# PSUM bank assignment for the broadcast constants, the node-stage accumulator and the message-table products in a fused GNN kernel

A Trainium2 kernel in raw Bass, reviewed for correctness before it was run.

## The reference

~~~python
import numpy as np
import jax
import jax.numpy as jnp
def _softmax(x, axis=-1):
    return jax.nn.softmax(x, axis=axis)
def _gelu(x):
    return jax.nn.gelu(x, approximate=True)
def _silu(x):
    return jax.nn.silu(x)
def _sigmoid(x):
    return jax.nn.sigmoid(x)
def _layernorm(x, axis=-1, eps=1e-05):
    m = jnp.mean(x, axis=axis, keepdims=True)
    v = jnp.var(x, axis=axis, keepdims=True)
    return (x - m) / jnp.sqrt(v + eps)
def _scatter_add(tgt, idx, src, axis=0):
    return tgt.at[idx].add(src)
def _segment_sum(src, seg, n):
    return jax.ops.segment_sum(src, seg, n)
kernel_name = 'mk_gnn_resnorm_d2_gnn_r8_b2e21c'
def setup_inputs(seed: int=0):
    np.random.seed(seed)
    _w = jnp.asarray
    def _rec_inputs():
        import jax
        import jax.numpy as jnp
        _gk = jax.random.key(seed)
        x = -0.000202 + 1 * jax.random.normal(jax.random.fold_in(_gk, 1), (12500, 128), jnp.float32)
        _s = jax.random.randint(jax.random.fold_in(_gk, 2), (100000,), 0, 12500, jnp.int32)
        _d = jax.random.randint(jax.random.fold_in(_gk, 3), (100000,), 0, 12500, jnp.int32)
        _loop = jnp.arange(12500, dtype=jnp.int32)
        src = jnp.concatenate([_s, _d, _loop])
        dst = jnp.concatenate([_d, _s, _loop])
        _o = jnp.argsort(dst, stable=True)
        src = src[_o]
        dst = dst[_o]
        edge_type_8 = jax.random.randint(jax.random.fold_in(_gk, 13), (212500,), 0, 8, jnp.int32)
        edge_weight = jax.random.uniform(jax.random.fold_in(_gk, 14), (212500,), jnp.float32, 0.0, 1)
        return (x, src, dst, edge_type_8, edge_weight)
    x, src, dst, edge_type_8, edge_weight = _rec_inputs()
    def _L0_gnn_setup():
        import jax, jax.numpy as jnp
        import numpy as np
        N_NODES = 6250
        N_EDGES = 75000
        D_IN = 128
        D_OUT = 128
        key = jax.random.key(seed)
        k = jax.random.split(key, 6)
        node_feats = jax.random.normal(k[0], (N_NODES, D_IN), dtype=jnp.float32)
        edge_feats = jax.random.uniform(k[1], (N_EDGES,), dtype=jnp.float32)
        src = jax.random.randint(k[2], (N_EDGES,), 0, N_NODES, dtype=jnp.int32)
        dst = jax.random.randint(k[3], (N_EDGES,), 0, N_NODES, dtype=jnp.int32)
        W_msg = jax.random.normal(k[4], (D_IN, D_IN), dtype=jnp.float32) * (1.0 / np.sqrt(D_IN))
        b_msg = jnp.zeros((D_IN,), dtype=jnp.float32)
        W_out = jax.random.normal(k[5], (D_IN, D_OUT), dtype=jnp.float32) * (1.0 / np.sqrt(D_IN))
        b_out = jnp.zeros((D_OUT,), dtype=jnp.float32)
        return {'node_feats': node_feats, 'edge_feats': edge_feats, 'src': src, 'dst': dst, 'W_msg': W_msg, 'b_msg': b_msg, 'W_out': W_out, 'b_out': b_out}
    _L0_gnn_all = _L0_gnn_setup()
    _L0_gnn_in = {k: v for k, v in _L0_gnn_all.items() if k in ('W_msg', 'b_msg', 'W_out', 'b_out')}
    del _L0_gnn_all
    def _L1_gnn_setup():
        import jax, jax.numpy as jnp
        import numpy as np
        N_ENT = 12500
        def _rgcn_layer(x, W, SW, b, src, dst, rel):
            xt = jnp.einsum('nd,rde->rne', x, W)
            msg = xt[rel, src]
            agg = jax.ops.segment_sum(msg, dst, num_segments=x.shape[0])
            return jax.nn.relu(agg + x @ SW + b)
        key = jax.random.key(seed)
        ks = jax.random.split(key, 8)
        d, R, E = (128, 8, 75000)
        scale = 1.0 / np.sqrt(d)
        return {'entity_emb': jax.random.normal(ks[0], (N_ENT, d), dtype=jnp.float32), 'w1': jax.random.normal(ks[1], (R, d, d), dtype=jnp.float32) * scale, 'sl1': jax.random.normal(ks[2], (d, d), dtype=jnp.float32) * scale, 'b1': jnp.zeros((d,), dtype=jnp.float32), 'w2': jax.random.normal(ks[3], (R, d, d), dtype=jnp.float32) * scale, 'sl2': jax.random.normal(ks[4], (d, d), dtype=jnp.float32) * scale, 'b2': jnp.zeros((d,), dtype=jnp.float32), 'edge_index': jax.random.randint(ks[5], (2, E), 0, N_ENT, dtype=jnp.int64), 'edge_type': jax.random.randint(ks[6], (E,), 0, R, dtype=jnp.int64)}
    _L1_gnn_all = _L1_gnn_setup()
    _L1_gnn_in = {k: v for k, v in _L1_gnn_all.items() if k in ('w1', 'sl1', 'b1', 'w2', 'sl2', 'b2')}
    del _L1_gnn_all
    return {'x': x, 'src': src, 'dst': dst, 'edge_type_8': edge_type_8, 'edge_weight': edge_weight, 'L0_gnn_W_msg': _L0_gnn_in['W_msg'], 'L0_gnn_b_msg': _L0_gnn_in['b_msg'], 'L0_gnn_W_out': _L0_gnn_in['W_out'], 'L0_gnn_b_out': _L0_gnn_in['b_out'], 'L1_gnn_w1': _L1_gnn_in['w1'], 'L1_gnn_sl1': _L1_gnn_in['sl1'], 'L1_gnn_b1': _L1_gnn_in['b1'], 'L1_gnn_w2': _L1_gnn_in['w2'], 'L1_gnn_sl2': _L1_gnn_in['sl2'], 'L1_gnn_b2': _L1_gnn_in['b2']}
def reference(x, src, dst, edge_type_8, edge_weight, L0_gnn_W_msg, L0_gnn_b_msg, L0_gnn_W_out, L0_gnn_b_out, L1_gnn_w1, L1_gnn_sl1, L1_gnn_b1, L1_gnn_w2, L1_gnn_sl2, L1_gnn_b2):
    import jax
    import jax.numpy as jnp
    def _L0_gnn_ref(node_feats, edge_feats, src, dst, W_msg, b_msg, W_out, b_out):
        import jax, jax.numpy as jnp
        import numpy as np
        N_NODES = 6250
        N_EDGES = 75000
        D_IN = 128
        D_OUT = 128
        edge_in = node_feats[src] * edge_feats[:, None]
        msg = jax.nn.relu(edge_in @ W_msg + b_msg)
        agg = jax.ops.segment_sum(msg, dst, num_segments=node_feats.shape[0])
        return jax.nn.relu(agg @ W_out + b_out)
    def _L1_gnn_ref(entity_emb, w1, sl1, b1, w2, sl2, b2, edge_index, edge_type):
        import jax, jax.numpy as jnp
        import numpy as np
        N_ENT = 12500
        def _rgcn_layer(x, W, SW, b, src, dst, rel):
            xt = jnp.einsum('nd,rde->rne', x, W)
            msg = xt[rel, src]
            agg = jax.ops.segment_sum(msg, dst, num_segments=x.shape[0])
            return jax.nn.relu(agg + x @ SW + b)
        src, dst = (edge_index[0], edge_index[1])
        x = _rgcn_layer(entity_emb, w1, sl1, b1, src, dst, edge_type)
        x = _rgcn_layer(x, w2, sl2, b2, src, dst, edge_type)
        return x
    edge_index = jnp.stack([src, dst])
    x = _layernorm(x + _L0_gnn_ref(x, edge_weight, src, dst, L0_gnn_W_msg, L0_gnn_b_msg, L0_gnn_W_out, L0_gnn_b_out), axis=-1)
    x = _layernorm(x + _L1_gnn_ref(x, L1_gnn_w1, L1_gnn_sl1, L1_gnn_b1, L1_gnn_w2, L1_gnn_sl2, L1_gnn_b2, edge_index, edge_type_8), axis=-1)
    return x
_drawn_inputs = setup_inputs
def setup_inputs(seed=0):
    import zlib
    import numpy as np
    out = dict(_drawn_inputs(seed))
    spreads = {'L0_gnn_b_msg': (0.0, 0.1),
     'L0_gnn_b_out': (0.0, 0.1),
     'L1_gnn_b1': (0.0, 0.493),
     'L1_gnn_b2': (0.0, 0.8)}
    factors = {}
    for name, (base, spread) in spreads.items():
        noise = np.random.default_rng([zlib.crc32(name.encode()), seed]).standard_normal(out[name].shape)
        drawn = base * np.exp(spread * noise) if base else spread * noise
        out[name] = jnp.asarray(drawn.astype(out[name].dtype))
    for name, factor in factors.items():
        out[name] = (out[name] * factor).astype(out[name].dtype)
    return out
~~~

## The kernel before

This version failed with a data race:

~~~text
PsumBankConflict: PSUM bank conflict (core 0): DVE READ(bank2) and the earlier PE WRITE(bank2) both use PSUM bank 2, partitions 0-31, and nothing orders them: the earlier instruction is PE instruction #274 and engine DVE is only synchronized with PE instructions through #270. Two engines may not access one 2048-byte PSUM bank within the same 32-partition quadrant at the same time, reads included and whether or not their bytes overlap (here partitions 0-127 on PE and 0-127 on DVE): the bank is one single-ported RAM per partition and the hardware does not arbitrate. On trn2 the NEFF runs to completion and NRT reports TRAINIUM_NC_ERROR_TYPE_PSUM_COLLISION (NRT_EXEC_COMPLETED_WITH_ERR, code 1004), a colliding read can return corrupted data and a colliding Activation or DVE write is mostly dropped; measured for every pairing of a PE write, an Activation read or write and a DVE read or write in one block, clean across quadrants and across banks. Order the two with a semaphore wait, or put them on different banks. (neuron-cc's scheduler fences such pairs, in a pass concourse does not run; Tile serializes the accesses to each PSUM bank.)
Prior Instruction I-14081 :  PE Matmult out=[dt.float32@bank2_set:[[512, 128], [1, 128]]] in=[dt.float32@onehot_set+384:[[2048, 128], [1, 128]], dt.float32@rows_set+384:[[4096, 128], [1, 128]]] start_tensor_calc=False stop_tensor_calc=False tile_size=(128, 128) tile_position=(0, 0) 
[cut]
~~~

Parts that the change does not touch are left out, as marked.

~~~python
from contextlib import ExitStack
import concourse.bass as bass
from concourse import mybir
P = 128
F32 = mybir.dt.float32
I32 = mybir.dt.int32
ALU = mybir.AluOpType
ACT = mybir.ActivationFunctionType
AX = mybir.AxisListType.X
UNROLL = 4
TPG = 8
HALF = TPG // 2
GROUP = TPG * P
ROWS = 104
NO_NODE = float(1 << 20)
LN_EPS = 1e-5
class Block:
    def __init__(self, b, first, u):
        self.b = b
        self.n = b + first
        self.u = u % UNROLL
class At:
# ... lines 23 to 50 left out
def build(nc, x, src, dst, edge_type, edge_weight, W_msg, b_msg, W_out, b_out,
          w1, sl1, b1, w2, sl2, b2, out):
    N, D = x.shape
    E = src.shape[0]
    R = w1.shape[0]
    assert D == P
    BLOCKS = -(-N // P)
    NP = BLOCKS * P
    TAIL = N - (BLOCKS - 1) * P
    GROUPS = -(-(-(-E // GROUP)) // UNROLL) * UNROLL
    EXTRA = -(-BLOCKS // UNROLL) * UNROLL
    SLOTS = -(-(GROUPS + EXTRA) // ROWS) * ROWS
    CHUNKS = SLOTS // ROWS
    assert GROUPS == 2 * ROWS and UNROLL % 2 == 0
    LAG = -(-(GROUPS // 2 * P - N) // P) + 1
    RD = R * D
    H = RD // 2
    ctx = ExitStack()
    with ctx:
        def sb(name, shape, dt=F32):
            return ctx.enter_context(nc.sbuf_tensor(name, shape, dt))
        def sem(name):
            return ctx.enter_context(nc.semaphore(name))
        def ring_sems(name, n):
            return [sem(f"{name}{i}") for i in range(n)]
        msg_table = nc.dram_tensor("msg_table", (N, D), F32, kind="Internal").ap()
        rel_tables = [nc.dram_tensor(f"rel_table{i}", (NP * R, D), F32, kind="Internal").ap()
                      for i in range(2)]
        x1_dram = nc.dram_tensor("x1_dram", (NP, D), F32, kind="Internal").ap()
        agg = sb("agg", [P, NP + P])
        msg_index = sb("msg_index", [P, SLOTS, TPG], I32)
        rel_index = sb("rel_index", [P, SLOTS, TPG], I32)
        place = sb("place", [P, SLOTS, TPG])
        weight = sb("weight", [P, SLOTS, TPG])
        base_row = sb("base_row", [1, SLOTS], I32)
        unfit_sb = sb("unfit_sb", [1, 1], I32)
        ident = sb("ident", [P, P])
        columns = sb("columns", [P, P])
        ones = sb("ones", [P, P])
        eps = sb("eps", [P, 1])
        wm = sb("wm", [P, D])
        wo = sb("wo", [P, D])
        bo = sb("bo", [1, D])
        bm = sb("bm", [P, D])
        wr = [sb(f"wr{i}", [P, RD]) for i in range(2)]
        ws = [sb(f"ws{i}", [P, D]) for i in range(2)]
        br = [sb(f"br{i}", [P, 1]) for i in range(2)]
        index = sb("index", [P, UNROLL, TPG], I32)
        rows = sb("rows", [P, UNROLL, TPG, D])
        onehot = sb("onehot", [P, 2, TPG, P])
        xin = sb("xin", [P, UNROLL, D])
        sums = sb("sums", [P, 2, P])
        y = sb("y", [P, 2, D])
        stats = sb("stats", [P, 2, 6])
        mv = sb("mv", [P, 2, 2])
        std = sb("std", [P, 2, 1])
        rstd = sb("rstd", [P, 2, 1])
        normed = sb("normed", [P, UNROLL, D])
        feat = sb("feat", [P, 2, P])
        tab = sb("tab", [P, UNROLL, RD])
        raws = [[sb(f"raw{c}_{a}", [P, GROUP], F32 if a == "weight" else I32)
                 for a in ("src", "dst", "type", "weight")] for c in range(2)]
        raw = raws[0]
        flt = [sb(f"flt_{a}", [P, GROUP]) for a in ("src", "rel", "place")]
        low = sb("low", [ROWS, CHUNKS])
        beyond = sb("beyond", [ROWS, 2])
        least = sb("least", [ROWS, 2])
        early = sb("early", [ROWS, 2])
        before = sb("before", [P, P])
        quads = rows[0:ROWS, :, :, :].rearrange("p u t (n f) -> p (u t n) f", f=4)
        sorted_dram = nc.dram_tensor("sorted_edges", (SLOTS * GROUP, 4), F32,
                                     kind="Internal").ap()
        member = sb("member", [P, BLOCKS])
        fill = sb("fill", [P, BLOCKS])
        fill_int = sb("fill_int", [P, BLOCKS], I32)
        rank = sb("rank", [P, BLOCKS])
        slot = sb("slot", [P, 1], I32)
        slot_f = sb("slot_f", [P, 1])
        quad = sb("quad", [P, 4])
        bank = [ctx.enter_context(nc.psum_tensor(f"bank{i}", [P, 512], F32)) for i in range(8)]
        ps_tab = [bank[0], bank[1]]
        ps_edge = [bank[2], bank[3]]
        ps_a = [bank[4], bank[5]]
        ps_t = [bank[6], bank[7]]
        ps_columns = bank[2][:, 256:256 + P]
        ps_bm = bank[3][:, 256:256 + D]
        s_const = sem("s_const")
        s_w = sem("s_w")
        s_raw = [ring_sems(f"s_raw{c}", 4) for c in range(2)]
        class LayoutSems:
            def __init__(self, name):
                self.clear = sem(f"{name}_clear")
                self.dve = sem(f"{name}_dve")
                self.flt = sem(f"{name}_flt")
                self.tr = sem(f"{name}_tr")
                self.te = sem(f"{name}_te")
                self.low = sem(f"{name}_low")
                self.cnt = sem(f"{name}_cnt")
                self.flag = sem(f"{name}_flag")
        lay, lay2 = LayoutSems("lay"), LayoutSems("lay2")
        s_quads = sem("s_quads")
        s_part = sem("s_part")
        s_partuse = sem("s_partuse")
        s_blank = sem("s_blank")
        s_blanked = sem("s_blanked")
        s_link = sem("s_link")
        s_member = sem("s_member")
        s_ranked = sem("s_ranked")
        s_quad = sem("s_quad")
        s_dealt = sem("s_dealt")
        s_start = sem("s_start")
        class NodeSems:
            def __init__(self, name, ln=False, table=False):
                if ln or not table or name == "msg":
                    self.xin = ring_sems(f"{name}_xin", UNROLL)
                    self.xuse = sem(f"{name}_xuse")
                if ln:
                    self.sums = sem(f"{name}_sums")
                    self.a = sem(f"{name}_a")
                    self.bn = sem(f"{name}_bn")
                    self.mv = sem(f"{name}_mv")
                    self.std = sem(f"{name}_std")
                    self.rstd = sem(f"{name}_rstd")
                    self.norm = sem(f"{name}_norm")
                    self.nst = ring_sems(f"{name}_nst", UNROLL)
                if table:
                    self.t = sem(f"{name}_t")
                    self.feat = sem(f"{name}_feat")
                    self.prod = sem(f"{name}_prod")
                    self.tabd = sem(f"{name}_tabd")
                    self.taba = sem(f"{name}_taba")
                    self.agg = sem(f"{name}_agg")
                    self.tst = ring_sems(f"{name}_tst", UNROLL)
        msg_sems = NodeSems("msg", table=True)
        node_sems = [NodeSems("n0", ln=True, table=True), NodeSems("n1", table=True),
                     NodeSems("n2", ln=True)]
        s_cut = sem("s_cut")
        s_pool_turn = sem("s_pool_turn")
        s_dve_turn = sem("s_dve_turn")
        s_zero = sem("s_zero")
        s_spread = sem("s_spread")
        class EdgeSems:
            def __init__(self, name):
                self.index = sem(f"{name}_index")
                self.rows = [ring_sems(f"{name}_rows{k}", 2) for k in range(UNROLL)]
                self.hot = sem(f"{name}_hot")
                self.scaled = sem(f"{name}_scaled")
                self.relu = sem(f"{name}_relu")
                self.prod = sem(f"{name}_prod")
                self.added = sem(f"{name}_added")
        edge_main, edge_extra = EdgeSems("e"), EdgeSems("x")
        block = ctx.enter_context(nc.Block())
        IN_ORDER = 2
        LOADS = [1, 3]
        BATCHES = 8
# ... lines 206 to 226 left out
        def dve_layout(sems, chunks, sorted_edges):
            link = [0]
            def linked(ins):
                ins.then_inc(sems.dve, 1)
                link[0] += 1
                nc.vector.wait_ge(sems.dve, link[0])
            if not sorted_edges:
                for k, empty in enumerate((0, int(NO_NODE), 0, 0)):
                    ins = nc.vector.memset(raws[1][k][96:ROWS, :], empty)
                ins.then_inc(sems.clear, 1)
            f_src, f_rel, f_place = (a[0:ROWS, :] for a in flt)
            for c in range(chunks):
# ... lines 239 to 261 left out
            nc.vector.wait_ge(sems.low, 1)
            ins = nc.vector.tensor_copy(base_row[0:1, 0:chunks * ROWS],
                                        bank[0][0:1, 0:chunks * ROWS])
            if not sorted_edges:
                nc.vector.wait_ge(sems.cnt, 1)
                ins = nc.vector.tensor_scalar(unfit_sb[0:1, 0:1], bank[1][0:1, 0:1],
                                              float(E - GROUPS * GROUP), None, ALU.add)
            ins.then_inc(sems.flag, 1)
        def pe_layout(sems, chunks, sorted_edges):
            batch = 0
            for c in range(chunks):
# ... lines 273 to 276 left out
                for a in (flt[0][0:ROWS, :], flt[1][0:ROWS, :], flt[2][0:ROWS, :], e_weight):
                    for h in range(2):
                        need(nc.tensor, sems.te, batch - 7)
                        for j in range(HALF):
                            t = h * HALF + j
                            ins = nc.tensor.transpose(bank[batch % 8][:, j * ROWS:(j + 1) * ROWS],
                                                      a[:, t * P:(t + 1) * P],
                                                      ident[0:ROWS, 0:ROWS])
                        ins.then_inc(sems.tr, 1)
                        batch += 1
            need(nc.tensor, sems.te, batch)
            for c in range(chunks):
                ins = nc.tensor.matmul(bank[0][0:1, c * ROWS:(c + 1) * ROWS], low[:, c:c + 1],
                                       ident[0:ROWS, 0:ROWS], start=True, stop=True)
            ins.then_inc(sems.low, 1)
            if not sorted_edges:
                faults = [a[:, c:c + 1] for a in (beyond, early) for c in range(chunks)]
                for i, a in enumerate(faults):
                    ins = nc.tensor.matmul(bank[1][0:1, 0:1], a, ones[0:ROWS, 0:1], start=i == 0,
                                           stop=i == len(faults) - 1)
                ins.then_inc(sems.cnt, 1)
            nc.tensor.wait_ge(sems.flag, 1)
        def act_layout(sems, chunks):
            batch = 0
            for c in range(chunks):
                for a in (msg_index, rel_index, place, weight):
                    for h in range(2):
                        nc.scalar.wait_ge(sems.tr, batch + 1)
                        nc.scalar.activation(
                            a[:, c * ROWS:(c + 1) * ROWS, h * HALF:(h + 1) * HALF],
                            bank[batch % 8][:, 0:HALF * ROWS].rearrange("p (j g) -> p g j",
                                                                        j=HALF),
                            ACT.Copy).then_inc(sems.te, 1)
                        batch += 1
            nc.scalar.wait_ge(sems.te, batch)
        EP = max(d for d in range(1, P + 1) if E % d == 0)
        TILES = E // EP
        PARTS = -(-TILES // GROUP)
        while TILES % PARTS:
            PARTS += 1
        PT = TILES // PARTS
# ... lines 318 to 333 left out
        def dve_sort():
            v = nc.vector
            links = [0]
            def linked(ins):
                ins.then_inc(s_link, 1)
                links[0] += 1
                v.wait_ge(s_link, links[0])
# ... lines 341 to 344 left out
            for n in range(2 * PARTS):
                deal = n >= PARTS
                v.wait_ge(s_part, 4 * 16 * (n + 1))
                for k in range(3):
                    ins = v.tensor_copy(flt[k][0:EP, 0:PT], raw[k][0:EP, 0:PT])
                linked(ins)
                linked(v.tensor_scalar(raw[0][0:EP, 0:PT], raw[1][0:EP, 0:PT], P.bit_length() - 1,
                                       None, ALU.logical_shift_right))
                if n == PARTS:
# ... lines 354 to 361 left out
                    v.wait_ge(s_start, 2)
                    linked(v.tensor_copy(sums[0:BLOCKS, 0, :], bank[2][0:BLOCKS, 0:P]))
                    v.sem_inc(s_start, 1)
                    v.wait_ge(s_start, 4)
                    linked(v.tensor_copy(fill[:, :], bank[3][:, 0:BLOCKS]))
                first, each = links[0], 7 if deal else 2
                with v.Fori(0, PT) as t:
                    step = [0]
                    def then(ins):
                        ins.then_inc(s_link, 1)
                        step[0] += 1
                        v.wait_ge(s_link, t * each + (first + step[0]))
# ... lines 374 to 378 left out
                    if deal:
                        then(v.tensor_tensor(out=rank[0:EP, :], in0=bank[0][0:EP, 0:BLOCKS],
                                             in1=fill[0:EP, :], op=ALU.add))
                        then(v.tensor_tensor(out=rank[0:EP, :], in0=rank[0:EP, :],
# ... lines 383 to 391 left out
                    then(v.tensor_tensor(out=fill[:, :], in0=fill[:, :],
                                         in1=bank[1][:, 0:BLOCKS], op=ALU.add))
                    each_is = step[0]
                assert each_is == each
                links[0] += each * PT
                v.sem_inc(s_partuse, 1)
        def pe_sort():
            p = nc.tensor
            for n in range(2 * PARTS):
                if n == PARTS:
                    p.wait_ge(s_start, 1)
                    p.transpose(bank[2][0:BLOCKS, 0:P], fill[:, :], ident[:, :]
                                ).then_inc(s_start, 1)
                    p.wait_ge(s_start, 3)
                    p.matmul(bank[3][:, 0:BLOCKS], sums[0:BLOCKS, 0, :],
                             before[0:BLOCKS, 0:BLOCKS], start=True, stop=True
                             ).then_inc(s_start, 1)
                with p.Fori(0, PT) as t:
                    p.wait_ge(s_member, t + (n * PT + 1))
                    p.matmul(bank[0][0:EP, 0:BLOCKS], before[0:EP, 0:EP], member[0:EP, :],
                             start=True, stop=True)
                    p.matmul(bank[1][:, 0:BLOCKS], ones[0:EP, :], member[0:EP, :],
                             start=True, stop=True).then_inc(s_ranked, 1)
        def pool_sort():
            g = nc.gpsimd
# ... lines 417 to 433 left out
        IDX_LEAD = 2
# ... lines 435 to 463 left out
        def dve_group(layer, sems, st, lead):
            k = st.u % 2
            need(nc.vector, sems.prod, st.n - 1)
            nc.vector.tensor_tensor(
                out=onehot[:, k, :, :],
                in0=ps_columns.unsqueeze(1).to_broadcast([P, TPG, P]),
                in1=group_cols(place, st, lead).rearrange("p o t -> p (o t)").unsqueeze(2)
                .to_broadcast([P, TPG, P]),
                op=ALU.is_equal).then_inc(sems.hot, 1)
            if layer == 0:
                w = group_cols(weight, st, lead)
                for h in range(2):
                    nc.vector.wait_ge(sems.rows[st.u][h], gathered(st))
                    for j in range(HALF):
                        t = h * HALF + j
                        ins = nc.vector.scalar_tensor_tensor(
                            out=rows[:, st.u, t, :], in0=rows[:, st.u, t, :],
                            scalar=w[:, 0, t:t + 1], in1=ps_bm, op0=ALU.mult, op1=ALU.add)
                    ins.then_inc(sems.scaled, 1)
        def dve_add(sems, st, lead):
            k = st.u % 2
# ... lines 485 to 491 left out
        def pe_group(layer, sems, st):
# ... lines 493 to 495 left out
            for h in range(2):
# ... lines 497 to 500 left out
                for j in range(HALF):
                    t = h * HALF + j
                    ins = nc.tensor.matmul(ps_edge[k][:, 0:P], rows[:, st.u, t, :],
                                           onehot[:, k, t, :], start=t == 0, stop=t == TPG - 1)
            ins.then_inc(sems.prod, 1)
        def edge_step(eng, layer, sems, at, per_step, groups, lead, first):
            for q in range(per_step):
# ... lines 508 to 523 left out
                elif st is not None:
                    if eng is nc.gpsimd:
                        pool_gather(layer, sems, st, lead)
                    elif eng is nc.tensor:
                        pe_group(layer, sems, st)
        def edge_loop(eng, layer, sems, groups, lead, first):
            pipeline(eng, lambda at: edge_step(eng, layer, sems, at, 1, groups, lead, first),
                     groups + (eng is nc.vector), (1, groups - IDX_LEAD))
        QUAD = 4
        SHEET = QUAD * P
        SHEETS = -(-N // SHEET)
        CUT = (N - (SHEETS - 1) * SHEET) // QUAD
        assert N % QUAD == 0
        sheet_in = tab[:, :, 0:QUAD * D]
        sheet_out = tab[:, :, QUAD * D:2 * QUAD * D]
        sheet_feat = rows[:, 0:2, 0:QUAD, :].rearrange("p k u n -> p k (u n)")
        def parts(st):
            return CUT if isinstance(st.b, int) and st.b == SHEETS - 1 else P
        def move_sheet(eng, st, slot, dram, load, semaphores):
            r = parts(st)
            runs = [(0, r)] if r % 16 == 0 else [(0, r // 16 * 16), (r // 16 * 16, r)]
            for n, (p0, p1) in enumerate(runs):
                if p0 == p1:
                    continue
                far = dram[at_index(st.b * SHEET + p0 * QUAD, (p1 - p0) * QUAD), :].rearrange(
                    "(p u) d -> p (u d)", u=QUAD)
                side = slot[p0:p1, st.u, :]
                to, of = (side, far) if load else (far, side)
                eng.dma_start(to, of).then_inc(semaphores[st.u] if n == 0 else s_cut, 16)
        def load_sheet(eng, st):
            need(eng, msg_sems.xuse, st.n - UNROLL + 1)
            move_sheet(eng, st, sheet_in, x, True, msg_sems.xin)
        def message_table(eng):
            s = msg_sems
            def emit(at):
                st = at.block(0, SHEETS)
                if eng is nc.sync and st is not None:
                    eng.wait_ge(s.tabd, st.n + 1)
                    move_sheet(eng, st, sheet_out, msg_table, False, s.tst)
                    ahead = at.block(-UNROLL, SHEETS)
                    if ahead is not None:
                        load_sheet(eng, ahead)
                if eng is nc.tensor and st is not None:
                    r = parts(st)
                    eng.wait_ge(s.xin[st.u], loaded(st))
                    if r % 16:
                        eng.wait_ge(s_cut, 16)
                    need(eng, s.feat, st.n - 1)
                    for u in range(QUAD):
                        ins = eng.transpose(ps_t[st.u % 2][:, u * P:u * P + r],
                                            sheet_in[0:r, st.u, u * D:(u + 1) * D],
                                            ident[0:r, 0:r])
                    ins.then_inc(s.xuse, 1)
                if eng is nc.scalar and st is not None:
                    eng.wait_ge(s.xuse, st.n + 1)
                    need(eng, s.prod, st.n - 1)
                    w = slice(0, parts(st))
                    to, of = (a.rearrange("p (u n) -> p u n", u=QUAD)[:, :, w]
                              for a in (sheet_feat[:, st.u % 2, :], ps_t[st.u % 2][:, :]))
                    eng.activation(to, of, ACT.Copy).then_inc(s.feat, 1)
                if eng is nc.vector and st is not None:
                    r = parts(st)
                    eng.wait_ge(s.prod, st.n + 1)
                    need(eng, s.tst[st.u], loaded(st) - 16)
                    eng.tensor_copy(sheet_out[0:r, st.u, :], ps_a[st.u % 2][0:r, :]
                                    ).then_inc(s.tabd, 1)
                st = at.block(1, SHEETS)
                if eng is nc.tensor and st is not None:
                    r = parts(st)
                    eng.wait_ge(s.feat, st.n + 1)
                    need(eng, s.tabd, st.n - 1)
                    for u in range(QUAD):
                        ins = eng.matmul(ps_a[st.u % 2][0:r, u * D:(u + 1) * D],
                                         sheet_feat[:, st.u % 2, u * P:u * P + r], wm[:, :],
                                         start=True, stop=True)
                    ins.then_inc(s.prod, 1)
            late = 1 if eng is nc.tensor else 0
            early = UNROLL if eng is nc.sync else 0
            pipeline(eng, emit, SHEETS + late, (late, SHEETS - 1 - early))
        PRODUCTS = (3, 0)
        LAST_STAGE = (4, 1, 2)
        LOAD_AHEAD = 2
        def act_nodes(layer, stage):
            sems = node_sems[layer]
            st = stage(PRODUCTS[layer] + 1) if layer < 2 else None
            if st is not None:
                k = st.u % 2
                nc.scalar.wait_ge(sems.prod, st.n + 1)
                need(nc.scalar, sems.tst[st.u], loaded(st) - 16)
                nc.scalar.activation(tab[:, st.u, H:RD], ps_tab[1][:, :], ACT.Copy
                                     ).then_inc(sems.taba, 1)
                nc.scalar.activation(agg[:, span(st)], ps_t[k][:, P:2 * P], ACT.Identity,
                                     bias=br[layer][:, :]).then_inc(sems.agg, 1)
            st = stage(0)
            if st is not None:
                k = st.u % 2
                if layer == 1:
                    need(nc.scalar, sems.prod, st.n - 1)
                    nc.scalar.activation(feat[:, k, :], agg[:, span(st)], ACT.Relu
                                         ).then_inc(sems.feat, 1)
                else:
                    need(nc.scalar, sems.a, st.n - 1)
                    nc.scalar.activation(sums[:, k, :], agg[:, span(st)],
                                         ACT.Copy if layer == 0 else ACT.Relu
                                         ).then_inc(sems.sums, 1)
            st = stage(3) if layer == 0 else None
            if st is not None:
                k = st.u % 2
                nc.scalar.wait_ge(sems.t, st.n + 1)
                need(nc.scalar, sems.prod, st.n - 1)
                nc.scalar.activation(feat[:, k, :], ps_t[k][:, 0:P], ACT.Copy
                                     ).then_inc(sems.feat, 1)
            st = stage(1)
            if st is not None and layer != 1:
                k = st.u % 2
                nc.scalar.wait_ge(sems.mv, st.n + 1)
                need(nc.scalar, sems.rstd, st.n - 1)
                nc.scalar.activation(std[:, k, :], mv[:, k, 1:2], ACT.Sqrt, bias=eps[:, :]
                                     ).then_inc(sems.std, 1)
        def pe_nodes(layer, stage):
            sems = node_sems[layer]
            st = stage(0) if layer != 1 else None
            if st is not None:
                k = st.u % 2
                nc.tensor.wait_ge(sems.sums, st.n + 1)
                need(nc.tensor, sems.xuse, st.n - 1)
                if layer == 0:
                    nc.tensor.matmul(ps_a[k][:, 0:D], sums[:, k, :], wo[:, :], start=True,
                                     stop=False)
                    ins = nc.tensor.matmul(ps_a[k][:, 0:D], ones[0:1, :], bo[0:1, :],
                                           start=False, stop=True)
                else:
                    ins = nc.tensor.transpose(ps_a[k][:, 0:D], sums[:, k, :], ident[:, :])
                ins.then_inc(sems.a, 1)
            st = stage(2) if layer == 0 else None
            if st is not None:
                k = st.u % 2
                nc.tensor.wait_ge(sems.norm, st.n + 1)
                need(nc.tensor, sems.feat, st.n - 1)
                need(nc.tensor, sems.agg, st.n - 1)
                nc.tensor.transpose(ps_t[k][:, 0:P], normed[:, st.u, :], ident[:, :]
                                    ).then_inc(sems.t, 1)
            st = stage(PRODUCTS[layer]) if layer < 2 else None
            if st is not None:
                k = st.u % 2
                nc.tensor.wait_ge(sems.feat, st.n + 1)
                need(nc.tensor, sems.tabd, st.n)
                need(nc.tensor, sems.agg, st.n)
                for h in range(2):
                    nc.tensor.matmul(ps_tab[h][:, :], feat[:, k, :],
                                     wr[layer][:, h * H:(h + 1) * H], start=True, stop=True)
                nc.tensor.matmul(ps_t[k][:, P:2 * P], ws[layer][:, :], feat[:, k, :],
                                 start=True, stop=True).then_inc(sems.prod, 1)
        def dve_nodes(layer, stage):
            sems = node_sems[layer]
            st = stage(PRODUCTS[layer] + 1) if layer < 2 else None
            if st is not None:
                nc.vector.wait_ge(sems.prod, st.n + 1)
                need(nc.vector, sems.tst[st.u], loaded(st) - 16)
                nc.vector.tensor_copy(tab[:, st.u, 0:H], ps_tab[0][:, :]).then_inc(sems.tabd, 1)
            st = stage(2) if layer != 1 else None
            if st is not None:
                k = st.u % 2
                nc.vector.wait_ge(sems.std, st.n + 1)
                nc.vector.reciprocal(rstd[:, k, :], std[:, k, :]).then_inc(sems.rstd, 1)
                nc.vector.wait_ge(sems.rstd, st.n + 1)
                need(nc.vector, sems.nst[st.u], loaded(st) - 16)
                if layer == 0:
                    need(nc.vector, sems.t, st.n - UNROLL + 1)
                nc.vector.tensor_scalar(normed[:, st.u, :], y[:, k, :], mv[:, k, 0:1],
                                        rstd[:, k, :], ALU.subtract, ALU.mult
                                        ).then_inc(sems.norm, 1)
            st = stage(1) if layer != 1 else None
            if st is not None:
                k = st.u % 2
                nc.vector.wait_ge(sems.xin[st.u], loaded(st))
                nc.vector.wait_ge(sems.a, st.n + 1)
                need(nc.vector, sems.norm, st.n - 1)
                nc.vector.scalar_tensor_tensor(
                    out=y[:, k, :], in0=ps_a[k][:, 0:D], scalar=0.0, in1=xin[:, st.u, :],
                    op0=ALU.max, op1=ALU.add).then_inc(sems.xuse, 1)
                nc.vector.wait_ge(sems.xuse, st.n + 1)
                nc.vector.bn_stats(stats[:, k, :], y[:, k, :]).then_inc(sems.bn, 1)
                nc.vector.wait_ge(sems.bn, st.n + 1)
                pass_waits(nc.vector, s_dve_turn)
                nc.vector.bn_aggr(mv[:, k, :], stats[:, k, :]).then_inc(sems.mv, 1)
        def sync_nodes(layer, stage):
            sems = node_sems[layer]
            st = stage(-LOAD_AHEAD) if layer != 1 else None
            if st is not None:
                r = rows_in(st) if layer == 0 else P
                need(nc.sync, sems.xuse, st.n - UNROLL + 1)
                nc.sync.dma_start(xin[0:r, st.u, :], (x if layer == 0 else x1_dram)[span(st, r), :]
                                  ).then_inc(sems.xin[st.u], 16)
            st = stage(PRODUCTS[layer] + 1) if layer < 2 else None
            if st is not None:
                nc.sync.wait_ge(sems.tabd, st.n + 1)
                nc.sync.wait_ge(sems.taba, st.n + 1)
                table = rel_tables[layer].rearrange("(n r) d -> n (r d)", r=R)
                nc.sync.dma_start(table[span(st), :], tab[:, st.u, :]).then_inc(sems.tst[st.u], 16)
            st = stage(2) if layer != 1 else None
            if st is not None:
                nc.sync.wait_ge(sems.norm, st.n + 1)
                r = P if layer == 0 else rows_in(st)
                to = x1_dram if layer == 0 else out
                nc.sync.dma_start(to[span(st, r), :], normed[0:r, st.u, :]
                                  ).then_inc(sems.nst[st.u], 16)
        def node_step(eng, layer, at, lag):
            run = {nc.scalar: act_nodes, nc.tensor: pe_nodes, nc.vector: dve_nodes,
                   nc.sync: sync_nodes}.get(eng)
            if run is not None:
                run(layer, lambda j: at.block(lag + j, BLOCKS))
        def node_loop(eng, layer):
            last = LOAD_AHEAD + LAST_STAGE[layer]
            pipeline(eng, lambda at: node_step(eng, layer, at, LOAD_AHEAD), BLOCKS + last,
                     (last, BLOCKS - 1))
        def fused_loop(eng, layer):
            def emit(at):
                edge_step(eng, layer, edge_main, at, 2, GROUPS, 0, layer * GROUPS)
                if eng is nc.scalar:
                    st = at.block(LAG, BLOCKS)
                    if st is not None:
                        done = at.s * 2 + (at.u * 2 + 1)
                        if at.static:
                            done = min(done, GROUPS)
                        eng.wait_ge(edge_main.added, done + layer * GROUPS)
                node_step(eng, layer, at, LAG)
            last = LAG + LAST_STAGE[layer]
            if eng is nc.gpsimd:
                pipeline(eng, emit, GROUPS // 2, (0, GROUPS // 2))
            elif eng is nc.sync:
                pipeline(eng, emit, BLOCKS + last, (last, BLOCKS - 1 + LAG - LOAD_AHEAD))
            else:
                pipeline(eng, emit, BLOCKS + last, (last, (GROUPS - IDX_LEAD) // 2))
        def all_stored(eng, ring, blocks=BLOCKS):
            for u in range(UNROLL):
                eng.wait_ge(ring[u], 16 * len(range(u, blocks, UNROLL)))
        def tables_ready(eng, layer):
            if layer == 0:
                all_stored(eng, msg_sems.tst, SHEETS)
                need(eng, s_cut, 32 if CUT % 16 else 0)
            else:
                all_stored(eng, node_sems[layer - 1].tst)
        def layers(eng, unfit):
# ... lines 768 to 794 left out
        weights = (
            (wm[:, :], W_msg), (wo[:, :], W_out), (bo[:, :], b_out.unsqueeze(0)),
            (bm[:, :], b_msg.partition_broadcast(P)),
            (ws[0][:, :], sl1), (ws[1][:, :], sl2),
# ... lines 799 to 801 left out
        WEIGHTS = 16 * len(weights)
# ... lines 803 to 816 left out
        def _(eng):
            eng.iota(columns[:, :], [[1, P]], base=0, channel_multiplier=0,
                     allow_small_or_imprecise_dtypes=True)
            eng.iota(least[:, :], [[ROWS * P // 2, IN_ORDER]], base=P // 2 - LAG * P,
                     channel_multiplier=P // 2, allow_small_or_imprecise_dtypes=True)
            eng.memset(ones[:, :], 1.0)
            eng.memset(eps[:, :], LN_EPS)
            eng.memset(ident[:, :], 0.0).then_inc(s_const, 1)
            eng.wait_ge(s_const, 1)
            eng.affine_select(out=ident[:, :], in_=ident[:, :], compare_op=ALU.not_equal,
                              fill=1.0, base=0, pattern=[[-1, P]], channel_multiplier=1)
            eng.affine_select(out=before[:, :], in_=ones[:, :], compare_op=ALU.is_ge,
                              fill=0.0, base=-1, pattern=[[1, P]], channel_multiplier=-1
                              ).then_inc(s_const, 1)
# ... lines 831 to 836 left out
        def _(eng):
# ... lines 838 to 840 left out
            with eng.If(unfit != 0):
                dve_sort()
                dve_layout(lay2, CHUNKS, True)
                eng.wait_ge(lay2.te, BATCHES * CHUNKS)
                eng.wait_ge(lay2.flag, 1)
# ... lines 846 to 848 left out
            eng.wait_ge(s_w, WEIGHTS)
            eng.tensor_copy(ps_columns, columns[:, :])
            eng.tensor_copy(ps_bm, bm[:, :]).then_inc(s_spread, 1)
            eng.wait_ge(s_spread, 1)
            layers(eng, unfit)
        @block.tensor
        def _(eng):
# ... lines 856 to 858 left out
            with eng.If(unfit != 0):
                pe_sort()
                pe_layout(lay2, CHUNKS, True)
            eng.wait_ge(s_w, WEIGHTS)
            message_table(eng)
# ... lines 864 to 875 left out
_INS = ['x', 'src', 'dst', 'edge_type_8', 'edge_weight', 'L0_gnn_W_msg', 'L0_gnn_b_msg',
        'L0_gnn_W_out', 'L0_gnn_b_out', 'L1_gnn_w1', 'L1_gnn_sl1', 'L1_gnn_b1', 'L1_gnn_w2',
        'L1_gnn_sl2', 'L1_gnn_b2']
def kernel(**inputs):
# ... lines 880 to 885 left out
    for name in _INS:
        a = _np.ascontiguousarray(inputs[name])
        arrays[f"in_{name}_dram"] = a
        args.append(nc.dram_tensor(f"in_{name}_dram", a.shape, _mybir.dt.from_np(a.dtype),
                                   kind="ExternalInput").ap())
    args.append(nc.dram_tensor("out_0_dram", inputs["x"].shape, _mybir.dt.float32,
# ... lines 892 to 896 left out
~~~

## The change

The edge loop's column numbers and message bias stay in PSUM for the Vector engine to read, but they move to a bank that no other engine uses during the edge and node loops. To free bank 5, the node-stage output `ps_a` shrinks from two banks to bank 4 alone, and the Tensor engine waits for the previous block's read before it writes again. The message table runs earlier and keeps both banks under the name `ps_sheet`, because the constants are copied in only after it has finished.

~~~diff
--- before.py
+++ after.py
@@ -129,12 +129,13 @@
         quad = sb("quad", [P, 4])
         bank = [ctx.enter_context(nc.psum_tensor(f"bank{i}", [P, 512], F32)) for i in range(8)]
         ps_tab = [bank[0], bank[1]]
         ps_edge = [bank[2], bank[3]]
-        ps_a = [bank[4], bank[5]]
+        ps_a = bank[4]
         ps_t = [bank[6], bank[7]]
-        ps_columns = bank[2][:, 256:256 + P]
-        ps_bm = bank[3][:, 256:256 + D]
+        ps_sheet = [bank[4], bank[5]]
+        ps_columns = bank[5][:, 0:P]
+        ps_bm = bank[5][:, P:P + D]
         s_const = sem("s_const")
         s_w = sem("s_w")
         s_raw = [ring_sems(f"s_raw{c}", 4) for c in range(2)]
         class LayoutSems:
@@ -584,17 +585,17 @@
                 if eng is nc.vector and st is not None:
                     r = parts(st)
                     eng.wait_ge(s.prod, st.n + 1)
                     need(eng, s.tst[st.u], loaded(st) - 16)
-                    eng.tensor_copy(sheet_out[0:r, st.u, :], ps_a[st.u % 2][0:r, :]
+                    eng.tensor_copy(sheet_out[0:r, st.u, :], ps_sheet[st.u % 2][0:r, :]
                                     ).then_inc(s.tabd, 1)
                 st = at.block(1, SHEETS)
                 if eng is nc.tensor and st is not None:
                     r = parts(st)
                     eng.wait_ge(s.feat, st.n + 1)
                     need(eng, s.tabd, st.n - 1)
                     for u in range(QUAD):
-                        ins = eng.matmul(ps_a[st.u % 2][0:r, u * D:(u + 1) * D],
+                        ins = eng.matmul(ps_sheet[st.u % 2][0:r, u * D:(u + 1) * D],
                                          sheet_feat[:, st.u % 2, u * P:u * P + r], wm[:, :],
                                          start=True, stop=True)
                     ins.then_inc(s.prod, 1)
             late = 1 if eng is nc.tensor else 0
@@ -645,16 +646,16 @@
             st = stage(0) if layer != 1 else None
             if st is not None:
                 k = st.u % 2
                 nc.tensor.wait_ge(sems.sums, st.n + 1)
-                need(nc.tensor, sems.xuse, st.n - 1)
+                need(nc.tensor, sems.xuse, st.n)
                 if layer == 0:
-                    nc.tensor.matmul(ps_a[k][:, 0:D], sums[:, k, :], wo[:, :], start=True,
+                    nc.tensor.matmul(ps_a[:, 0:D], sums[:, k, :], wo[:, :], start=True,
                                      stop=False)
-                    ins = nc.tensor.matmul(ps_a[k][:, 0:D], ones[0:1, :], bo[0:1, :],
+                    ins = nc.tensor.matmul(ps_a[:, 0:D], ones[0:1, :], bo[0:1, :],
                                            start=False, stop=True)
                 else:
-                    ins = nc.tensor.transpose(ps_a[k][:, 0:D], sums[:, k, :], ident[:, :])
+                    ins = nc.tensor.transpose(ps_a[:, 0:D], sums[:, k, :], ident[:, :])
                 ins.then_inc(sems.a, 1)
             st = stage(2) if layer == 0 else None
             if st is not None:
                 k = st.u % 2
@@ -699,9 +700,9 @@
                 nc.vector.wait_ge(sems.xin[st.u], loaded(st))
                 nc.vector.wait_ge(sems.a, st.n + 1)
                 need(nc.vector, sems.norm, st.n - 1)
                 nc.vector.scalar_tensor_tensor(
-                    out=y[:, k, :], in0=ps_a[k][:, 0:D], scalar=0.0, in1=xin[:, st.u, :],
+                    out=y[:, k, :], in0=ps_a[:, 0:D], scalar=0.0, in1=xin[:, st.u, :],
                     op0=ALU.max, op1=ALU.add).then_inc(sems.xuse, 1)
                 nc.vector.wait_ge(sems.xuse, st.n + 1)
                 nc.vector.bn_stats(stats[:, k, :], y[:, k, :]).then_inc(sems.bn, 1)
                 nc.vector.wait_ge(sems.bn, st.n + 1)
~~~

## The check

The check is the build for the chip, then a run in the instruction-level simulator with its race detector on. The run must end, and the outputs must be finite and agree with the reference within bounds. The ways it can end:

A. it passes
B. a data race: two accesses to the same memory (SBUF, PSUM or DRAM) that nothing orders, a PSUM bank conflict among them
C. a semaphore race: a wait that different increments can meet, or an increment or clear that is not ordered with a wait and can change what the wait sees
D. deadlock or hang: instructions wait on each other for ever, whether the build finds the cycle, the simulator stops, or the run times out
E. NaN or inf turns up in an output or on the way
F. wrong values: finite, but they differ from the reference by more than the check allows
G. a read of memory that was never written or still holds another tile's data, or an access out of bounds
H. the build refuses the kernel: no space, an operand or instruction that the hardware rules do not allow, or a check of the builder such as low-precision accumulation
I. the chip stops the program with an error

## The review, before the run

**The reported conflict.** The Vector engine read `ps_columns` in bank 2 while PE wrote `ps_edge[0]` in the same bank. The Trainium skill's PSUM page says two engines must be kept apart per bank and quadrant, whatever the columns. After the change the loop-time owners are:
- banks 0 and 1: `ps_tab`
- banks 2 and 3: `ps_edge`
- bank 4: `ps_a`
- bank 5: `ps_columns` and `ps_bm`
- banks 6 and 7: `ps_t`

In the loops only DVE touches bank 5, so the conflict is gone for both constants.

**Bank 5 before the loops (least trusted).** `ps_sheet[1]` is bank 5, and each odd sheet's products fill all 512 columns. The copy `eng.tensor_copy(ps_columns, columns[:, :])` must therefore follow the whole message table.
- DVE's `message_table(eng)` call is in the omitted lines. PE calls it in its own block after `s_w`, so DVE most likely calls it in the three lines hidden just above its `s_w` wait.
- PE instruction counts fit. The layout has 64 transposes, 2 `low` matmuls and 4 fault matmuls, which is 70. The table adds 25 sheets × 8 = 200, which makes 270.
- The old report has DVE synchronized through #270 when it reads `ps_columns`. So DVE had finished its table waits before that group. This does not by itself place the copy after the table.
- With that order, `eng.wait_ge(s.prod, st.n + 1)` up to 25 orders every PE write of bank 5 before the copy.
- DVE's own read of sheet 23 precedes its write to bank 5 on one in-order engine, with the sheet 24 copy between them.
- ACT's layout reads of bank 5 are ordered through `need(nc.tensor, sems.te, batch)` and then `sems.low`.

**Single `ps_a`.** PE writes block n after `need(nc.tensor, sems.xuse, st.n)`, so n DVE reads are complete, including block n-1. The old `st.n - 1` would have been one short for a single bank. DVE reads after `sems.a >= n + 1`. `xuse` gets one increment per block, from `scalar_tensor_tensor` alone.

**Deadlock.** In trip T, PE stage 0 handles block n and now waits for DVE stage 1 on block n-1, which DVE runs in the same trip.
- That DVE work needs `a >= n`, which PE produced in trip T-1, and `std` of block n-2, which ACT produced in trip T-1.
- DVE stage 4 needs `prod` of block n-4, also from PE trip T-1.
- Of PE's work in trip T, DVE's edge work in trip T needs only the groups, and PE issues those before `node_step`.
- ACT stage 0 needs `added` and `a >= n-1`. Neither depends on PE's node work of trip T.
- No cycle arises. Layer 2 has the same shape, and block 0 asks for count 0.

**Handover of bank 4.** Sheet 24 uses `ps_sheet[0]`, and PE's last table wait is only `tabd >= 23`. PE's first `ps_a` write comes at trip LAG = 8, after it has waited on edge semaphores that DVE raises after the sheet 24 copy. Layer 2's first write follows layer 1's exchanges with DVE.

**Checked and safe.**
- Every visible `ps_a[k]` use is converted: two in the message table, three in `pe_nodes`, one in `dve_nodes`.
- The two-matmul group in `ps_a` is issued back to back with `start=True` then `start=False`. No other group opens in bank 4 between them.
- Each DVE instruction has at most one PSUM tensor input, which is the limit on the skill's PSUM page.
- `ps_bm` ends at column 256 of a 512-column bank, and both copies are fp32.
- `s_spread` still orders the copies before DVE's own reads.
- `sums` keeps two buffers guarded by `a`, and `y` keeps two guarded by `norm`. Both guards are unchanged.
- `ps_tab` and `ps_t` waits are unchanged and cover their readers through `tabd`, `agg` and `feat`.
- Values are unchanged: `w * (xW) + b` and the fp32 one-hot comparison.

**What remains open.** The hidden DVE lines could place the table after the copy, which would give a bank conflict or wrong one-hots. The detector might also object to DVE's unfenced write after its own read of bank 5.

Chances: A 85%, B 8%, C 1%, D 2%, E 0.5%, F 2%, G 0.5%, H 0.5%, I 0.5%.
Forecast: A.

## The result

The version failed with a data race.

~~~text
RaceCondition: Single-core race (core 0)
WRITE(bank5) without proper synchronization with prior op READ(bank5) which is DVE instruction #46, but this WRITE is only synchronized with DVE instructions through #45.
Prior Instruction I-5712 : DVE TensorCopy wait:S[msg_tst3]>=R[DVE_tmp_5696] out=[dt.float32@tab_set+3584:[[4096, 128], [1, 512]]] in=[dt.float32@bank5_set:[[512, 128], [1, 512]]]  update:S[msg_tabd]++1
Current Instruction I-5721 : DVE TensorCopy wait:S[s_w]>=160 out=[dt.float32@bank5_set:[[512, 128], [1, 128]]] in=[dt.float32@columns_set:[[128, 128], [1, 128]]] 
~~~

## The repair

A later version passed the same check. Against the failing version:

~~~diff
--- before.py
+++ after.py
@@ -842,18 +842,19 @@
             with eng.If(unfit != 0):
                 dve_sort()
                 dve_layout(lay2, CHUNKS, True)
                 eng.wait_ge(lay2.te, BATCHES * CHUNKS)
                 eng.wait_ge(lay2.flag, 1)
             message_table(eng)
             eng.wait_ge(s_zero, 1)
             eng.wait_ge(lay.te, BATCHES * IN_ORDER)
             eng.wait_ge(s_w, WEIGHTS)
+            eng.wait_ge(msg_sems.tabd, SHEETS)
             eng.tensor_copy(ps_columns, columns[:, :])
             eng.tensor_copy(ps_bm, bm[:, :]).then_inc(s_spread, 1)
             eng.wait_ge(s_spread, 1)
             layers(eng, unfit)
         @block.tensor
         def _(eng):
             eng.wait_ge(s_const, 2)
             pe_layout(lay, IN_ORDER, False)
             unfit = window_check(eng)
~~~

## Why

**The fault.** From the message table on, bank 5 now holds two things in turn. During the message table it is `ps_sheet[1]`, from `ps_sheet = [bank[4], bank[5]]`. Afterwards it holds the constants, from `ps_columns = bank[5][:, 0:P]` and `ps_bm = bank[5][:, P:P + D]`. The Vector engine does both the last read of the old contents and the first write of the new. No wait between the two proves that read complete.

**Which read.** There are ceil(12500 / 512) = 25 sheets, numbered 0 to 24. Odd sheets use bank 5, so the last read of it is sheet 23, with `st.u` = 3. The message fits: the prior copy waits on `msg_tst3`, and its output offset 3584 is slot 3 × 1024 plus 512, the start of `sheet_out`. The read covers columns 0 to 511 and the write covers columns 0 to 127, so they overlap.

**Why the proof stops at #45.**
- Two visible routes tell DVE that its own table copies are complete. The `tst` waits, by way of the stores, reach only the copy four sheets back; the route through PE reaches further.
- For sheet 24, PE executes `need(eng, s.tabd, st.n - 1)`, which asks for `tabd` of 23. That covers the copies of sheets 0 to 22.
- PE then raises `prod`, and DVE's `eng.wait_ge(s.prod, st.n + 1)` for sheet 24 passes that knowledge back to DVE.
- The next table copy, sheet 23, stays unproven. On this count sheet 22 is #45 and sheet 23 is #46, which agrees with the message.
- The sheet 24 copy reads bank 4, so it does not conflict with the constants.

After the table, DVE passes waits on `s_zero`, `lay.te` and `s_w`, then runs `eng.tensor_copy(ps_columns, columns[:, :])`. The message shows that none of these carries the completion of the sheet 23 copy. For these two Vector engine copies the checker does not take issue order as completion, so it reports a write after a read that is not proven finished.

**Why the version before did not meet this.** Its constants lay in banks 2 and 3, while the table products used banks 4 and 5. The constant copies therefore overwrote nothing that the table read. The move to bank 5 removed the reported PE conflict and created this reuse.

**The repair.** The single added line is `eng.wait_ge(msg_sems.tabd, SHEETS)`. Each sheet's copy raises `tabd` by one when it completes, so a count of 25 means every table read of banks 4 and 5 is done. The wait stands before both constant copies, so it covers `ps_bm` as well as the reported `ps_columns`. It is a real completion wait on the reading instructions, which makes it a cure and not a way round the check. It cannot block for ever, because all 25 increments come from instructions earlier in DVE's own stream. The repair has no other lines.

**What is not settled.** Waiting for 24 should also cover sheet 23; this was not run. The bodies of `need`, `pipeline` and `At` are left out, so the counts rest on their evident meaning. The message and the repair agree with those counts.

## On a chip

Nothing shown establishes harm on a chip. The Trainium skill's page "VectorE: DVE Perf Modes" measures stale data for an unfenced read after a write on this engine, and says that one intervening Vector instruction removed it; it gives no measurement of a write after an earlier instruction's read, and here the sheet 24 copy lies between the two. The bank collisions of the PSUM page are between two different engines or between two TensorE writes, so they do not apply to this pair.

## The review in hindsight

The step that went wrong is "DVE's own read of sheet 23 precedes its write to bank 5 on one in-order engine, with the sheet 24 copy between them." It took issue order on one engine for completion.

The visible code argues against that. In `dve_nodes` the engine waits on its own semaphore before overwriting a buffer that it alone reads and writes: `need(nc.vector, sems.norm, st.n - 1)` guards `y` between the `tensor_scalar` that reads it and the `scalar_tensor_tensor` that rewrites it. The review listed this guard as safe, yet did not ask for its counterpart on bank 5.

The review also had the deciding number. For bank 4 it wrote "PE's last table wait is only `tabd >= 23`". Carried back through `prod`, that number proves the copies only up to sheet 22 and leaves sheet 23 open.

The closing remark named the exact pair: "The detector might also object to DVE's unfenced write after its own read of bank 5." It was left as a remainder, with B at 8% shared with a misplaced table, instead of being traced. The other worry, that the hidden lines might place the table after the copy, proved empty: the table comes first.

## What to carry to other kernels

When a buffer or PSUM bank is given a second use, find its last reader under the old use and require a semaphore wait or an explicit drain that proves this reader complete before the first new write, even when both run on the same engine. Follow the proof with numbers: a double-buffered loop that waits for n - 1 can leave its last two trips unproven on exit. A change that cures a conflict between two engines by moving data to another bank must be checked again against everything that used that bank before.
